# Tail MLP stage reworked (the aggregate's W1 product, the b3 bias and the residual add), and the slots of the message-pass schedule moved

A Trainium2 kernel in raw Bass, reviewed for correctness before it was run.

## The reference

~~~python
import numpy as np
import jax
import jax.numpy as jnp
def _softmax(x, axis=-1):
    return jax.nn.softmax(x, axis=axis)
def _gelu(x):
    return jax.nn.gelu(x, approximate=True)
def _silu(x):
    return jax.nn.silu(x)
def _sigmoid(x):
    return jax.nn.sigmoid(x)
def _layernorm(x, axis=-1, eps=1e-05):
    m = jnp.mean(x, axis=axis, keepdims=True)
    v = jnp.var(x, axis=axis, keepdims=True)
    return (x - m) / jnp.sqrt(v + eps)
def _scatter_add(tgt, idx, src, axis=0):
    return tgt.at[idx].add(src)
def _segment_sum(src, seg, n):
    return jax.ops.segment_sum(src, seg, n)
kernel_name = 'mk_gnn_preln_d2_gnn_r8_fe1c5e'
def setup_inputs(seed: int=0):
    np.random.seed(seed)
    _w = jnp.asarray
    def _rec_inputs():
        import jax
        import jax.numpy as jnp
        _gk = jax.random.key(seed)
        x = -0.0003713 + 1 * jax.random.normal(jax.random.fold_in(_gk, 1), (6250, 128), jnp.float32)
        _s = jax.random.randint(jax.random.fold_in(_gk, 2), (100000,), 0, 6250, jnp.int32)
        _d = jax.random.randint(jax.random.fold_in(_gk, 3), (100000,), 0, 6250, jnp.int32)
        _loop = jnp.arange(6250, dtype=jnp.int32)
        src = jnp.concatenate([_s, _d, _loop])
        dst = jnp.concatenate([_d, _s, _loop])
        _o = jnp.argsort(dst, stable=True)
        src = src[_o]
        dst = dst[_o]
        edge_attr_128 = 9.41057e-06 + 1 * jax.random.normal(jax.random.fold_in(_gk, 13), (206250, 128), jnp.float32)
        return (x, src, dst, edge_attr_128)
    x, src, dst, edge_attr_128 = _rec_inputs()
    def _L0_gnn_setup():
        import jax, jax.numpy as jnp
        import numpy as np
        N_NODES = 12500
        N_EDGES = 200000
        D_IN = 128
        D_OUT = 128
        BN_EPS = 1e-05
        key = jax.random.key(seed)
        ks = jax.random.split(key, 6)
        X = jax.random.normal(ks[0], (N_NODES, D_IN), dtype=jnp.float32)
        W = jax.random.normal(ks[1], (D_OUT, D_IN), dtype=jnp.float32) * (1.0 / np.sqrt(D_IN))
        b = jax.random.normal(ks[2], (D_OUT,), dtype=jnp.float32) * 0.01
        gamma = jnp.ones((D_OUT,), dtype=jnp.float32)
        beta = jnp.zeros((D_OUT,), dtype=jnp.float32)
        src = jax.random.randint(ks[3], (N_EDGES,), 0, N_NODES, dtype=jnp.int64 if jax.config.read('jax_enable_x64') else jnp.int32)
        dst = jax.random.randint(ks[4], (N_EDGES,), 0, N_NODES, dtype=jnp.int64 if jax.config.read('jax_enable_x64') else jnp.int32)
        return {'X': X, 'W': W, 'b': b, 'gamma': gamma, 'beta': beta, 'src': src, 'dst': dst}
    _L0_gnn_all = _L0_gnn_setup()
    _L0_gnn_in = {k: v for k, v in _L0_gnn_all.items() if k in ('W', 'b', 'gamma', 'beta')}
    del _L0_gnn_all
    def _L1_gnn_setup():
        import jax, jax.numpy as jnp
        import numpy as np
        N_NODES = 12500
        N_EDGES = 200000
        N_GRAPHS = 64
        D_X = 128
        D_E = 128
        D_U = 128
        HIDDEN = 128
        OUT = 128
        IN_SIZE = D_X + D_E + D_U
        key = jax.random.key(seed)
        ks = jax.random.split(key, 10)
        x = jax.random.normal(ks[0], (N_NODES, D_X), dtype=jnp.float32)
        edge_index = jax.random.randint(ks[1], (2, N_EDGES), 0, N_NODES, dtype=jnp.int64)
        edge_attr = jax.random.normal(ks[2], (N_EDGES, D_E), dtype=jnp.float32)
        u = jax.random.normal(ks[3], (N_GRAPHS, D_U), dtype=jnp.float32)
        batch = jnp.sort(jax.random.randint(ks[4], (N_NODES,), 0, N_GRAPHS, dtype=jnp.int64))
        W1 = jax.random.normal(ks[5], (IN_SIZE, HIDDEN), dtype=jnp.float32) * (1.0 / np.sqrt(IN_SIZE))
        b1 = jnp.zeros((HIDDEN,), dtype=jnp.float32)
        W2 = jax.random.normal(ks[6], (HIDDEN, HIDDEN), dtype=jnp.float32) * (1.0 / np.sqrt(HIDDEN))
        b2 = jnp.zeros((HIDDEN,), dtype=jnp.float32)
        W3 = jax.random.normal(ks[7], (HIDDEN, OUT), dtype=jnp.float32) * (1.0 / np.sqrt(HIDDEN))
        b3 = jnp.zeros((OUT,), dtype=jnp.float32)
        return {'x': x, 'edge_index': edge_index, 'edge_attr': edge_attr, 'u': u, 'batch': batch, 'W1': W1, 'b1': b1, 'W2': W2, 'b2': b2, 'W3': W3, 'b3': b3}
    _L1_gnn_all = _L1_gnn_setup()
    _L1_gnn_in = {k: v for k, v in _L1_gnn_all.items() if k in ('u', 'W1', 'b1', 'W2', 'b2', 'W3', 'b3')}
    del _L1_gnn_all
    return {'x': x, 'src': src, 'dst': dst, 'edge_attr_128': edge_attr_128, 'L0_gnn_W': _L0_gnn_in['W'], 'L0_gnn_b': _L0_gnn_in['b'], 'L0_gnn_gamma': _L0_gnn_in['gamma'], 'L0_gnn_beta': _L0_gnn_in['beta'], 'L1_gnn_u': _L1_gnn_in['u'], 'L1_gnn_W1': _L1_gnn_in['W1'], 'L1_gnn_b1': _L1_gnn_in['b1'], 'L1_gnn_W2': _L1_gnn_in['W2'], 'L1_gnn_b2': _L1_gnn_in['b2'], 'L1_gnn_W3': _L1_gnn_in['W3'], 'L1_gnn_b3': _L1_gnn_in['b3']}
def reference(x, src, dst, edge_attr_128, L0_gnn_W, L0_gnn_b, L0_gnn_gamma, L0_gnn_beta, L1_gnn_u, L1_gnn_W1, L1_gnn_b1, L1_gnn_W2, L1_gnn_b2, L1_gnn_W3, L1_gnn_b3):
    import jax
    import jax.numpy as jnp
    def _L0_gnn_ref(X, W, b, gamma, beta, src, dst):
        import jax, jax.numpy as jnp
        import numpy as np
        N_NODES = 12500
        N_EDGES = 200000
        D_IN = 128
        D_OUT = 128
        BN_EPS = 1e-05
        H = X @ W.T + b
        mu = jnp.mean(H, axis=0)
        var = jnp.mean(jnp.square(H - mu), axis=0)
        H = (H - mu) * jax.lax.rsqrt(var + BN_EPS) * gamma + beta
        n = X.shape[0]
        ones = jnp.ones(dst.shape, dtype=H.dtype)
        deg_hat = 1.0 + jax.ops.segment_sum(ones, dst, num_segments=n)
        dinv = jax.lax.rsqrt(deg_hat)
        norm = dinv[src] * dinv[dst]
        msg = H[src] * norm[:, None]
        out = jax.ops.segment_sum(msg, dst, num_segments=n)
        out = out + H * (dinv * dinv)[:, None]
        return jax.nn.relu(out)
    def _L1_gnn_ref(x, edge_index, edge_attr, u, batch, W1, b1, W2, b2, W3, b3):
        import jax, jax.numpy as jnp
        import numpy as np
        N_NODES = 12500
        N_EDGES = 200000
        N_GRAPHS = 64
        D_X = 128
        D_E = 128
        D_U = 128
        HIDDEN = 128
        OUT = 128
        IN_SIZE = D_X + D_E + D_U
        edge_dst = edge_index[1]
        agg = jax.ops.segment_sum(edge_attr, edge_dst, num_segments=x.shape[0])
        model_in = jnp.concatenate([x, agg, u[batch]], axis=1)
        h = jax.nn.relu(model_in @ W1 + b1)
        h = jax.nn.relu(h @ W2 + b2)
        return h @ W3 + b3
    edge_index = jnp.stack([src, dst])
    batch0 = jnp.zeros((6250,), jnp.int32)
    h = jnp.maximum(_layernorm(x, axis=-1), 0.0)
    x = x + _L0_gnn_ref(h, L0_gnn_W, L0_gnn_b, L0_gnn_gamma, L0_gnn_beta, src, dst)
    h = jnp.maximum(_layernorm(x, axis=-1), 0.0)
    x = x + _L1_gnn_ref(h, edge_index, edge_attr_128, L1_gnn_u, batch0, L1_gnn_W1, L1_gnn_b1, L1_gnn_W2, L1_gnn_b2, L1_gnn_W3, L1_gnn_b3)
    return x
_drawn_inputs = setup_inputs
def setup_inputs(seed=0):
    import zlib
    import numpy as np
    out = dict(_drawn_inputs(seed))
    spreads = {'L0_gnn_gamma': (1.0, 0.6),
     'L0_gnn_beta': (0.0, 0.1),
     'L1_gnn_b1': (0.0, 0.345),
     'L1_gnn_b2': (0.0, 0.1),
     'L1_gnn_b3': (0.0, 0.1)}
    factors = {'L0_gnn_b': 8.0}
    for name, (base, spread) in spreads.items():
        noise = np.random.default_rng([zlib.crc32(name.encode()), seed]).standard_normal(out[name].shape)
        drawn = base * np.exp(spread * noise) if base else spread * noise
        out[name] = jnp.asarray(drawn.astype(out[name].dtype))
    for name, factor in factors.items():
        out[name] = (out[name] * factor).astype(out[name].dtype)
    return out
~~~

## The kernel before

This version passed the check below.

Parts that the change does not touch are left out, as marked.

~~~python
from contextlib import ExitStack
import concourse.bass as bass
from concourse import mybir
F32 = mybir.dt.float32
F32R = mybir.dt.float32r
BF16 = mybir.dt.bfloat16
F16 = mybir.dt.float16
I32 = mybir.dt.int32
ALU = mybir.AluOpType
ACT = mybir.ActivationFunctionType
AX = mybir.AxisListType
P = 128
TILE = 128
GT = 4
W = 24
WT = 6
CG = 5
CT = CG * GT
CP = CG * W
WC = 96
DPI = 2
NG1 = 8
NG2 = DPI * CG
NGS = NG1 + NG2
HOTS = 4
ATTRS = 6
GATHERS = 4
EPS = 1e-5
TABLE = F16
NOWHERE = 1.0e6
FAR = NOWHERE / 4
def gnn_kernel(nc, x, src, dst, edge_attr, w_gcn, b_gcn, gamma, beta, u, w1, b1, w2, b2, w3, b3, out):
    N, D = x.shape
    E = src.shape[0]
    assert D == P and WT * CT == CP <= P
    NC = 512
    BC = NC // P
    NB = -(-N // P)
    CHUNKS = -(-NB // BC)
    FB = N // P
    TAILN = N - FB * P
    GE = GT * TILE
    FULL = E // GE
    OVER = (FULL + 1) * GE - E
    STEPS = -(-(FULL + 1) // NGS)
    NG = STEPS * NGS
    GG = STEPS * NG1
    DG = NG - GG
    DCH = DG // CG
    DT = DG * GT
    COUNTED = 9 * CG
    DS = -(-(FULL + 1) // COUNTED)
    NGP = -(-max(NG, DS * COUNTED) // CG) * CG
    FIVES = NGP // CG
    RC = -(-NG // P)
    RD = GG // P
    AW = N + WC
    KEYS = NB * WT
    assert E % GE and FB == NB - 1 == (CHUNKS - 1) * BC and AW >= NB * P and NB <= P
    assert 3 * RC * GE <= NB * P and RC * P <= 512 and KEYS <= 512
    assert NGS % ATTRS == 0 and NG1 % GATHERS == 0
    def width(c):
        return min(BC, NB - c * BC)
    table = nc.dram_tensor("scaled_h_table", (NB * P, P), F32, kind="Internal").ap()
    src_rows = src[0:FULL * GE].rearrange("(g e) -> g e", e=GE)
# ... lines 66 to 73 left out
    with ExitStack() as ctx:
        def sb(name, shape, dt=F32, scope=ctx):
            return scope.enter_context(nc.sbuf_tensor(name, shape, dt))
        def bank(name, shape, scope):
            return scope.enter_context(nc.psum_tensor(name, shape, F32))
        def sem(name, scope):
            return scope.enter_context(nc.semaphore(name))
# ... lines 81 to 88 left out
        table_sb = sb("table_sb", [P, NB, 2, P], F32R)
        acc = sb("acc", [P, 2, AW])
        mean = sb("mean", [P, NB])
        var = sb("var", [P, NB])
# ... lines 93 to 109 left out
        iota_lo = sb("iota_lo", [P, P], F16)
        iota_key = sb("iota_key", [P, KEYS], F16)
        ident = sb("ident", [P, P])
        ones_row = sb("ones_row", [1, P])
        ones_col = sb("ones_col", [P, 1], BF16)
        eps_col = sb("eps_col", [P, 1])
        w1_sb = sb("w1_sb", [P, 3, P])
        w2_sb = sb("w2_sb", [P, P])
        w3_sb = sb("w3_sb", [P, P])
        b3_row = sb("b3_row", [1, P])
        cols = sb("cols", [P, 6])
        B_GCN, GAMMA, BETA, B1, B2, U = (cols[:, k:k + 1] for k in range(6))
        b1u = sb("b1u", [P, 1])
        bn = sb("bn", [P, 8])
        def layer_norm_stats(v, link, stats, var_ready, root_ready, norm_ready):
            m0, m1, s0, s1 = stats[:, :, 1], stats[:, :, 4], stats[:, :, 2], stats[:, :, 5]
            v.tensor_tensor(mean[:], m0, m1, ALU.add)
            v.tensor_tensor(shift[:], m0, m1, ALU.subtract)
            link(v.tensor_tensor(rstd[:], s0, s1, ALU.add))
# ... lines 129 to 139 left out
        linear = ExitStack()
        space = acc[:].rearrange("p a n -> p (a n)")
        xs = space[:, 0:NB * P].rearrange("p (b f) -> p b f", f=P)
        wg_t = sb("wg_t", [P, P], scope=linear)
        h_ring = sb("h_ring", [P, 2, BC, P], scope=linear)
        ht_ring = sb("ht_ring", [P, 2, NC], scope=linear)
        sums = sb("sums", [P, 2, CHUNKS + 1], scope=linear)
        with ExitStack() as scope:
# ... lines 148 to 171 left out
            turn = [bank(f"turn{k}", [P, GT, P], scope) for k in range(2)]
            ps_turn = [bank(f"ps_turn{k}", [P, BC, P], scope) for k in range(2)]
            ps_lin = [bank(f"ps_lin{k}", [P, NC], scope) for k in range(2)]
            ps_row = bank("ps_row", [P, 512], scope)
            ps_small = bank("ps_small", [P, 512], scope)
            (x_in, dst_in, src_in, last_in, w_in, dst_cast, src_cast, last_put, zeroed, ident_ok, consts, turned,
             dst_read, src_read, limits, rows_t, spread, spread_read, dve_step, var_ok, root_ok, norm_ok,
             w_turned, wg_ready, b1u_done) = (sem(n, scope) for n in
                  "x_in dst_in src_in last_in w_in dst_cast src_cast last_put zeroed ident_ok consts turned "
                  "dst_read src_read limits rows_t spread spread_read ln_step var_ok root_ok norm_ok "
                  "w_turned wg_ready b1u_done".split())
            W_LOADS = 11
            CONSTS = 8
            def rows(c):
                return min(P, FULL + 1 - c * P)
            turns = [("dst", c, True) for c in range(RC)] + [("dst", c, False) for c in range(RD, RC)]
            DST_TURNS = len(turns)
            turns += [("src", c, True) for c in range(RD + 1)] + [("src", c, False) for c in range(RD, RC)]
            def dense_part(c):
                first = max(0, GG - c * P)
                return first, c * P + first - GG
            with nc.Block() as block:
                @block.sync
                def _(sp):
# ... lines 196 to 201 left out
                    sp.dma_start(raw_last[:], dst_last).then_inc(last_in, 16)
                    sp.dma_start(xs[:, 0:FB, :], x_full).then_inc(x_in, 16)
                    sp.wait_ge(zeroed, 1)
                    sp.dma_start(xs[0:TAILN, FB, :], x[FB * P:N, :]).then_inc(x_in, 16)
                    sp.dma_start(w_raw[:], w_gcn).then_inc(w_in, 16)
                    for k, vec in enumerate((b_gcn, gamma, beta, b1, b2)):
                        sp.dma_start(cols[:, k:k + 1], vec.rearrange("(p a) -> p a", a=1)).then_inc(w_in, 16)
                    sp.dma_start(U, u[0:1, :].rearrange("a p -> p a")).then_inc(w_in, 16)
                    sp.dma_start(w1_sb[:], w1.rearrange("(k p) n -> p k n", p=P)).then_inc(w_in, 16)
                    sp.dma_start(w2_sb[:], w2).then_inc(w_in, 16)
                    sp.dma_start(w3_sb[:], w3).then_inc(w_in, 16)
                    sp.dma_start(b3_row[:], b3.rearrange("(a n) -> a n", a=1)).then_inc(w_in, 16)
                    sp.wait_ge(dst_cast, 2)
                    sp.dma_start(edge_f[last:last + 1, RC - 1, :], last_f[:]).then_inc(last_put, 16)
                    load_rows(src_rows, src_in)
                    sp.dma_start(raw[last:last + 1, RC - 1, :], src_last).then_inc(src_in, 16)
                    sp.wait_ge(last_put, 16)
                    sp.wait_ge(src_in, 16 * (RC + 1))
                @block.gpsimd
                def _(pool):
                    pool.memset(xs[:, FB:NB, :], 0.0).then_inc(zeroed, 1)
                    pool.memset(ident[:], 0.0).then_inc(consts, 1)
                    pool.wait_ge(consts, 1)
                    pool.affine_select(out=ident[:], in_=ident[:], compare_op=ALU.not_equal, fill=1.0, base=0,
                                       pattern=[[-1, P]], channel_multiplier=1).then_inc(ident_ok, 1)
                    for target, pattern in ((iota_c, [[1, WC]]), (iota_lo, [[1, P]]), (iota_key, [[1, KEYS]]),
                                            (nodes_row, [[0, CT], [1, WT]]), (wide_nodes_row, [[0, CG], [1, W]])):
                        pool.iota(target[:], pattern, base=0, channel_multiplier=0,
                                  allow_small_or_imprecise_dtypes=True).then_inc(consts, 1)
                    pool.memset(ones_row[:], 1.0).then_inc(consts, 1)
                    pool.memset(ones_col[:], 1.0).then_inc(consts, 1)
                    pool.wait_ge(consts, CONSTS)
                @block.vector
                def _(v):
# ... lines 236 to 334 left out
                    SPREADS = -(-DT // 512)
# ... lines 336 to 362 left out
                def _(act):
# ... lines 364 to 369 left out
                    for t in range(DST_TURNS, len(turns)):
# ... lines 371 to 375 left out
                        else:
                            first, place = dense_part(c)
                            n = rows(c)
                            target = lo_int[:, place:place + n - first, :]
                        act.copy(target.rearrange("p g t -> p t g"), turn[t % 2][:, :, first:n]).then_inc(src_read, 1)
                    act.wait_ge(var_ok, 1)
                    act.activation(rstd[:], var[:], ACT.Sqrt, bias=eps_col[:]).then_inc(root_ok, 1)
                @block.tensor
                def _(pe):
# ... lines 385 to 437 left out
                    pe.matmul(ps_small[0:CP, 0:DCH], nodes_row[:], ones_row[:, 0:DCH], start=False, stop=True)\
                      .then_inc(spread, 1)
                    pe.wait_ge(w_in, 16 * W_LOADS)
                    pe.wait_ge(spread_read, -(-DT // 512) + 1)
                    pe.transpose(ps_small[:, 128:256], w_raw[:], ident[:]).then_inc(w_turned, 1)
# ... lines 443 to 445 left out
                    pe.wait_ge(wg_ready, 1)
                    pe.matmul(ps_small[:, 448:449], w1_sb[:, 2, :], U, start=True, stop=True).then_inc(b1u_done, 1)
        span = nc.values_load(span_int[0:1, 0:1], min_val=0, max_val=N * (W // WT))
        chunk_span = nc.values_load(span_int[0:1, 1:2], min_val=0, max_val=N)
# ... lines 450 to 455 left out
        with ExitStack() as scope:
            QS = COUNTED // CG
# ... lines 458 to 476 left out
            def degree_pass(with_linear):
# ... lines 478 to 490 left out
                with nc.Block() as block:
# ... lines 492 to 530 left out
                    if with_linear:
                        @block.scalar
                        def _(act):
                            link = chained(act, bn_step)
                            for c in range(CHUNKS + 2):
# ... lines 536 to 550 left out
                                if c >= 2:
                                    k = c - 2
                                    act.wait_ge(lin_ready, k + 1)
                                    act.activation(h_t[:, k * NC:min(N, (k + 1) * NC)],
                                                   ps_lin[k % 2][:, 0:min(N, (k + 1) * NC) - k * NC], ACT.Identity,
                                                   bias=B_GCN, accum_out=sums[:, 0, k:k + 1]).then_inc(lin_saved, 1)
                            act.wait_ge(lin_saved, CHUNKS)
                            link(act.activation(sums[:, 0, 0:CHUNKS], sums[:, 0, 0:CHUNKS], ACT.Identity,
# ... lines 559 to 568 left out
                    def _(pe):
# ... lines 570 to 584 left out
                        def count(s, b, reuse):
# ... lines 586 to 592 left out
                            ins.then_inc(counted, 1)
                        def place(s, b, first=False, last=False):
                            pe.wait_ge(weighed, s + 1)
                            for k in range(QS):
# ... lines 597 to 610 left out
                        else:
                            count(0, 0, False)
                            count(1, 1, False)
                            place(0, 0, first=True)
                            count(2, 0, True)
# ... lines 616 to 626 left out
            with nc.If(passes > 1):
                with nc.Fori(1, passes):
                    degree_pass(False)
            with nc.Fori(0, passes):
                with nc.Block() as block:
# ... lines 632 to 634 left out
        with ExitStack() as scope:
            broot_ok, bn_link = (sem(n, scope) for n in ("broot_ok", "bn_link"))
            with nc.Block() as block:
                @block.scalar
                def _(act):
                    act.activation(bn[:, 2:3], bn[:, 1:2], ACT.Sqrt, bias=eps_col[:]).then_inc(broot_ok, 1)
                @block.vector
                def _(v):
# ... lines 643 to 651 left out
        with ExitStack() as scope:
            row_ring = sb("row_ring", [P, 2, BC, P], scope=scope)
            ps_rows = [bank(f"ps_rows{k}", [P, BC, P], scope) for k in range(2)]
            deg_root, dinv_ok, h_back, row_ready, high_ready, low_ready = (
                sem(n, scope) for n in ("deg_root", "dinv_ok", "h_back", "row_ready", "high_ready",
                                        "low_ready"))
            row_out = [sem(f"row_out{k}", scope) for k in range(2)]
            with nc.Block() as block:
                @block.gpsimd
                def _(pool):
                    pool.memset(acc[:], 0.0)
                @block.tensor
                def _(pe):
                    for c in range(CHUNKS):
                        if c >= 2:
                            pe.wait_ge(row_ready, c - 1)
                        for k in range(width(c)):
                            b = c * BC + k
                            ins = pe.transpose(ps_rows[c % 2][:, k, :], h_t[:, b * P:(b + 1) * P], ident[:])
                        ins.then_inc(h_back, 1)
                @block.scalar
                def _(act):
                    act.activation(dinv[:], dinv[:], ACT.Sqrt, bias=1.0).then_inc(deg_root, 1)
                    for c in range(CHUNKS):
                        n = width(c)
                        act.wait_ge(row_ready, c + 1)
                        act.copy(table_sb[:, c * BC:c * BC + n, 0, :], row_ring[:, c % 2, 0:n, :])\
                           .then_inc(high_ready, 1)
                @block.vector
                def _(v):
# ... lines 682 to 684 left out
                    def low_part(c):
                        n = width(c)
                        v.wait_ge(high_ready, c + 1)
                        v.tensor_tensor(table_sb[:, c * BC:c * BC + n, 1, :], row_ring[:, c % 2, 0:n, :],
                                        table_sb[:, c * BC:c * BC + n, 0, :].bitcast(F32), ALU.subtract)\
                         .then_inc(low_ready, 1)
                    for c in range(CHUNKS):
                        n = width(c)
                        if c >= 2:
                            v.wait_ge(row_out[c % 2], 16 * (c // 2))
                            v.wait_ge(low_ready, c - 1)
                        v.wait_ge(h_back, c + 1)
                        v.tensor_tensor(row_ring[:, c % 2, 0:n, :], ps_rows[c % 2][:, 0:n, :],
                                        dinv[:, c * BC:c * BC + n].unsqueeze(2).to_broadcast([P, n, P]), ALU.mult)\
                         .then_inc(row_ready, 1)
                        if c >= 1:
# ... lines 701 to 703 left out
                def _(sp):
                    for c in range(CHUNKS):
                        n = width(c)
                        sp.wait_ge(row_ready, c + 1)
                        sp.dma_start(table_blocks[:, c * BC:c * BC + n, :], row_ring[:, c % 2, 0:n, :])\
                          .then_inc(row_out[c % 2], 16)
                    for k in range(2):
                        sp.wait_ge(row_out[k], 16 * ((CHUNKS - k + 1) // 2))
        early.close()
        PHASE = ["g", "e", "g", "e", "c", "e", "g", "e", "g", "e"]
        SLOTS = [0, 2, 4, 6, 8, 9, 11, 13, 15, 16]
        ITEMS = PHASE * DPI
        NI = len(ITEMS)
        AT = [CT * (j // len(PHASE)) + SLOTS[j % len(PHASE)] for j in range(NI)]
        LAG = 3
        ATTR = [j for j in range(NI) if ITEMS[j] != "c"]
        GATH = [j for j in range(NI) if ITEMS[j] == "g"]
        DENSE = [j for j in range(NI) if ITEMS[j] == "e"]
        CHNK = [j for j in range(NI) if ITEMS[j] == "c"]
        PARTS = [b for b in range(2, CT)]
        BLOCKS_AT = {q: range(NB * k // len(PARTS), NB * (k + 1) // len(PARTS)) for k, q in enumerate(PARTS)}
        def start_of(j):
            return (GATH.index(j) if j in GATH else NG1 + DENSE.index(j) if j in DENSE else NGS + CHNK.index(j))
        def group_of(j, s):
            return s * NG1 + GATH.index(j) if j in GATH else GG + s * NG2 + DENSE.index(j)
        with ExitStack() as scope:
            counts_sb = [sb(f"counts_sb{k}", [P, NB, CP], F32R, scope) for k in range(2)]
            lo_hot = sb("lo_hot", [P, HOTS, P], BF16, scope)
            key_hot = sb("key_hot", [P, HOTS, KEYS], BF16, scope)
# ... lines 733 to 742 left out
            tile_moved, moved, hot_ready, built, saved, multiplied, low_saved, product_ready, index_ready, \
                item_hot, gathers_open = (
                sem(n, scope) for n in ("tile_moved", "moved", "hot_ready", "built", "saved", "multiplied",
                                        "low_saved", "product_ready", "index_ready", "item_hot",
                                        "gathers_open"))
            attr_in = [sem(f"attr_in{k}", scope) for k in range(ATTRS)]
            gather_in = [sem(f"gather_in{k}", scope) for k in range(NG1)]
            summed = [sem(f"summed{j}", scope) for j in range(NI)]
            added = [sem(f"added{j}", scope) for j in range(NI)]
            per_pass = (moved, hot_ready, built, saved, multiplied, low_saved, product_ready, index_ready,
                        gathers_open,
# ... lines 754 to 772 left out
            with nc.Fori(0, passes):
# ... lines 774 to 792 left out
                with nc.Fori(0, chunk_passes):
# ... lines 794 to 805 left out
                    with nc.Block() as block:
# ... lines 807 to 826 left out
                        @block.gpsimd
                        def _(pool):
                            def step(s):
                                for k in range(NG1):
                                    pool.wait_ge(index_ready, s * NG1 + k + 1)
                                    if k >= GATHERS:
                                        pool.wait_ge(summed[GATH[k - GATHERS]], s + 1)
                                    else:
                                        need(pool, summed[GATH[k - GATHERS]], s)
                                    pool.sem_inc(gathers_open, 1)
                                    for t in range(GT):
# ... lines 838 to 845 left out
                        def _(act):
                            def next_index(s, k):
                                need(act, gather_in[k], s * 16 * GT)
                                g = src_t[:, bass.ds(s * NG1 + k, 1), :].rearrange("p a t -> p (a t)")
                                act.copy(index[:, k, :], g).then_inc(index_ready, 1)
                            def save_product(s, phase):
                                need(act, multiplied, s * DPI + phase - 1)
# ... lines 853 to 855 left out
                            def step(s):
                                for pair in range(DPI * CT // 2):
                                    phase, q = divmod(2 * pair, CT)
                                    act.wait_ge(built, s * DPI * CT + 2 * pair + 2)
                                    if q == 0:
                                        need(act, multiplied, s * DPI + phase - 1)
# ... lines 862 to 945 left out
                        def _(pe):
                            def multiply(s, phase, blocks):
                                b = 1 - phase
                                if blocks[0] == 0:
                                    pe.wait_ge(saved, (s * DPI + phase) * (CT // 2))
                                    need(pe, product_ready, s * DPI + phase - 2)
                                for h in blocks:
# ... lines 953 to 978 left out
                            def step(s):
                                zero = isinstance(s, int) and s == 0
                                for q in range(DPI * CT):
                                    phase, slot = divmod(q, CT)
                                    if q % 2 == 0:
                                        need(pe, saved, s * (DPI * CT // 2) + q // 2 - 1)
                                    pe.wait_ge(hot_ready, s * DPI * CT + q + 1)
                                    pe.matmul(ps_counts[q // 2 % 2][:, q % 2, 0:KEYS], lo_hot[:, q % HOTS, :],
                                              key_hot[:, q % HOTS, :], start=True, stop=True).then_inc(built, 1)
                                    if slot in BLOCKS_AT and not (zero and phase == 0):
                                        multiply(s, phase, BLOCKS_AT[slot])
                                    if q in AT:
                                        j = AT.index(q)
# ... lines 992 to 1008 left out
        with ExitStack() as scope:
            def ring(name):
                return sb(name, [P, 2, NC], scope=scope)
            xs = sb("xs2", [P, NB, P], scope=scope)
            stats = sb("stats2", [P, NB, 6], scope=scope)
            self_ring, conv_ring, relu_ring, h2_ring, h2t_ring, z1_ring, z2_ring, y_ring = (
                ring(n) for n in ("self_ring", "conv_ring", "relu_ring", "h2_ring", "h2t_ring", "z1_ring", "z2_ring",
                                  "y_ring"))
            ps_turn, ps_1, ps_2, ps_3 = ([bank(f"ps_{n}{k}", [P, NC], scope) for k in range(2)]
                                         for n in ("t", "one", "two", "three"))
            (zeroed, self_ready, conv_turned, conv_ready, relu_ready, x1_ready, var_ok, root_ok, norm_ok, dve_step,
             h2_ready, h2_turned, h2t_ready, m1_ready, z1_ready, m2_ready, z2_ready, m3_ready, y_ready) = (
                sem(f"mlp_{n}", scope) for n in
                "zeroed self_ready conv_turned conv_ready relu_ready x1_ready var_ok root_ok norm_ok dve_step "
                "h2_ready h2_turned h2t_ready m1_ready z1_ready m2_ready z2_ready m3_ready y_ready".split())
            x_in = [sem(f"mlp_x_in{c}", scope) for c in range(CHUNKS)]
            y_out = [sem(f"y_out{k}", scope) for k in range(2)]
            def chunk(rows_of, c):
                return rows_of[:, c * BC:c * BC + width(c), :].rearrange("p b f -> p (b f)")
            def slot(buffers, c):
                return buffers[:, c % 2, 0:width(c) * P]
            with nc.Block() as block:
                @block.sync
                def _(sp):
                    for c in range(CHUNKS - 1):
                        sp.dma_start(xs[:, c * BC:(c + 1) * BC, :], x_full[:, c * BC:(c + 1) * BC, :])\
                          .then_inc(x_in[c], 16)
                    sp.wait_ge(zeroed, 1)
                    sp.dma_start(xs[0:TAILN, FB, :], x[FB * P:N, :]).then_inc(x_in[CHUNKS - 1], 16)
                    for c in range(CHUNKS):
                        sp.wait_ge(y_ready, c + 1)
                        rows_of = y_ring[:, c % 2, :].rearrange("p (b f) -> p b f", b=BC)
                        if c < CHUNKS - 1:
                            sp.dma_start(out_full[:, c * BC:(c + 1) * BC, :], rows_of).then_inc(y_out[c % 2], 16)
                        else:
                            sp.dma_start(out[FB * P:N, :], rows_of[0:TAILN, 0, :]).then_inc(y_out[c % 2], 16)
                    for k in range(2):
                        sp.wait_ge(y_out[k], 16 * ((CHUNKS - k + 1) // 2))
                @block.gpsimd
                def _(pool):
                    pool.memset(xs[:, FB, :], 0.0).then_inc(zeroed, 1)
                    for c in range(CHUNKS):
                        n = width(c)
                        if c >= 2:
                            pool.wait_ge(conv_ready, c - 1)
                        parts = table_sb[:, c * BC:c * BC + n, :, :].bitcast(F32)
                        pool.tensor_tensor(slot(self_ring, c).rearrange("p (b f) -> p b f", b=n), parts[:, :, 0, :],
                                           parts[:, :, 1, :], ALU.add).then_inc(self_ready, 1)
                @block.vector
                def _(v):
                    link = chained(v, dve_step)
                    def add_conv(c):
                        v.wait_ge(x_in[c], 16)
                        v.wait_ge(relu_ready, c + 1)
                        v.tensor_tensor(chunk(xs, c), slot(relu_ring, c), chunk(xs, c), ALU.add).then_inc(x1_ready, 1)
                        v.wait_ge(x1_ready, c + 1)
                        for b in range(c * BC, c * BC + width(c)):
                            ins = v.bn_stats(stats[:, b, :], xs[:, b, :])
                        return ins
                    for c in range(CHUNKS):
                        v.wait_ge(self_ready, c + 1)
                        v.wait_ge(conv_turned, c + 1)
                        if c >= 2:
                            v.wait_ge(relu_ready, c - 1)
                        v.tensor_tensor(slot(conv_ring, c), ps_turn[c % 2][:, 0:width(c) * P], slot(self_ring, c),
                                        ALU.add).then_inc(conv_ready, 1)
                        if c >= 1:
                            add_conv(c - 1)
                    link(add_conv(CHUNKS - 1))
                    layer_norm_stats(v, link, stats, var_ok, root_ok, norm_ok)
                    for s in range(CHUNKS + 3):
                        if s < CHUNKS:
                            v.wait_ge(h2_turned, s + 1)
                            if s >= 2:
                                v.wait_ge(m1_ready, s - 1)
                            v.tensor_copy(slot(h2t_ring, s), ps_turn[s % 2][:, 0:width(s) * P]).then_inc(h2t_ready, 1)
                        if s >= 3:
                            c = s - 3
                            v.wait_ge(m3_ready, c + 1)
                            if c >= 2:
                                v.wait_ge(y_out[c % 2], 16 * (c // 2))
                            v.tensor_tensor(slot(y_ring, c), ps_3[c % 2][:, 0:width(c) * P], chunk(xs, c), ALU.add)\
                             .then_inc(y_ready, 1)
                @block.scalar
                def _(act):
                    for c in range(CHUNKS):
                        act.wait_ge(conv_ready, c + 1)
                        if c >= 2:
                            act.wait_ge(x1_ready, c - 1)
                        for k in range(width(c)):
                            b = c * BC + k
                            part = slice(k * P, (k + 1) * P)
                            ins = act.activation(relu_ring[:, c % 2, part], conv_ring[:, c % 2, part], ACT.Relu,
                                                 scale=dinv[:, b:b + 1])
                        ins.then_inc(relu_ready, 1)
                    act.wait_ge(var_ok, 1)
                    act.activation(rstd[:], var[:], ACT.Sqrt, bias=eps_col[:]).then_inc(root_ok, 1)
                    act.wait_ge(norm_ok, 1)
                    for s in range(CHUNKS + 2):
                        if s < CHUNKS:
                            if s >= 2:
                                act.wait_ge(h2_turned, s - 1)
                            for k in range(width(s)):
                                n = s * BC + k
                                ins = act.activation(h2_ring[:, s % 2, k * P:(k + 1) * P], xs[:, n, :], ACT.Relu,
                                                     scale=rstd[:, n:n + 1], bias=shift[:, n:n + 1])
                            ins.then_inc(h2_ready, 1)
                        if 1 <= s <= CHUNKS:
                            c = s - 1
                            act.wait_ge(m1_ready, c + 1)
                            if c >= 2:
                                act.wait_ge(m2_ready, c - 1)
                            act.activation(slot(z1_ring, c), ps_1[c % 2][:, 0:width(c) * P], ACT.Relu, bias=b1u[:])\
                               .then_inc(z1_ready, 1)
                        if s >= 2:
                            c = s - 2
                            act.wait_ge(m2_ready, c + 1)
                            if c >= 2:
                                act.wait_ge(m3_ready, c - 1)
                            act.activation(slot(z2_ring, c), ps_2[c % 2][:, 0:width(c) * P], ACT.Relu, bias=B2)\
                               .then_inc(z2_ready, 1)
                @block.tensor
                def _(pe):
                    for c in range(CHUNKS):
                        if c >= 2:
                            pe.wait_ge(conv_ready, c - 1)
                        for k in range(width(c)):
                            b = c * BC + k
                            ins = pe.transpose(ps_turn[c % 2][:, k * P:(k + 1) * P], acc[:, 0, b * P:(b + 1) * P],
                                               ident[:])
                        ins.then_inc(conv_turned, 1)
                    pe.wait_ge(conv_ready, CHUNKS)
                    for s in range(CHUNKS + 3):
                        if s < CHUNKS:
                            pe.wait_ge(h2_ready, s + 1)
                            if s >= 2:
                                pe.wait_ge(h2t_ready, s - 1)
                            for k in range(width(s)):
                                part = slice(k * P, (k + 1) * P)
                                ins = pe.transpose(ps_turn[s % 2][:, part], h2_ring[:, s % 2, part], ident[:])
                            ins.then_inc(h2_turned, 1)
                        if 1 <= s <= CHUNKS:
                            c = s - 1
                            n = width(c) * P
                            pe.wait_ge(h2t_ready, c + 1)
                            if c >= 2:
                                pe.wait_ge(z1_ready, c - 1)
                            pe.matmul(ps_1[c % 2][:, 0:n], w1_sb[:, 0, :], slot(h2t_ring, c), start=True, stop=False)
                            pe.matmul(ps_1[c % 2][:, 0:n], w1_sb[:, 1, :], acc[:, 1, c * NC:c * NC + n],
                                      start=False, stop=True).then_inc(m1_ready, 1)
                        if 2 <= s <= CHUNKS + 1:
                            c = s - 2
                            pe.wait_ge(z1_ready, c + 1)
                            if c >= 2:
                                pe.wait_ge(z2_ready, c - 1)
                            pe.matmul(ps_2[c % 2][:, 0:width(c) * P], w2_sb[:], slot(z1_ring, c), start=True,
                                      stop=True).then_inc(m2_ready, 1)
                        if s >= 3:
                            c = s - 3
                            pe.wait_ge(z2_ready, c + 1)
                            if c >= 2:
                                pe.wait_ge(y_ready, c - 1)
                            for k in range(width(c)):
                                part = slice(k * P, (k + 1) * P)
                                pe.matmul(ps_3[c % 2][:, part], z2_ring[:, c % 2, part], w3_sb[:], start=True,
                                          stop=False)
                                ins = pe.matmul(ps_3[c % 2][:, part], ones_row[:], b3_row[:], start=False, stop=True)
                            ins.then_inc(m3_ready, 1)
_INS = ['x', 'src', 'dst', 'edge_attr_128', 'L0_gnn_W', 'L0_gnn_b', 'L0_gnn_gamma', 'L0_gnn_beta', 'L1_gnn_u',
        'L1_gnn_W1', 'L1_gnn_b1', 'L1_gnn_W2', 'L1_gnn_b2', 'L1_gnn_W3', 'L1_gnn_b3']
_OUTS = [((6250, 128), 'float32')]
def kernel(**inputs):
    import numpy as _np
    import concourse.bacc as _bacc
    from concourse import mybir as _mybir
    from concourse.bass_utils import run_bass_kernel_spmd as _run
    nc = _bacc.Bacc("TRN2", target_bir_lowering=False, num_devices=1)
    arrays, args = {}, []
    for name in _INS:
        a = _np.ascontiguousarray(inputs[name])
        arrays[f"in_{name}_dram"] = a
        args.append(nc.dram_tensor(f"in_{name}_dram", a.shape, _mybir.dt.from_np(a.dtype), kind="ExternalInput").ap())
    for i, (shape, dtype) in enumerate(_OUTS):
        dt = _mybir.dt.from_np(_np.dtype(dtype))
        args.append(nc.dram_tensor(f"out_{i}_dram", shape, dt, kind="ExternalOutput").ap())
# ... lines 1194 to 1198 left out
~~~

## The change

The change takes matmul work off the critical second half of the last block. The aggregate's product with the second third of W1 is computed while the convolution chunks are being turned, and is stored in place in `acc[:, 1]`. VectorE then adds it to the h2 product into `agg_ring`. The b3 bias is no longer a rank-one matmul per block: it is loaded broadcast into `b3_rows`, and GpSimd adds it to the residual in `x3_ring`. In the message pass, three items of each phase move one slot later among its 20 slots, and the count multiply starts one slot later.

~~~diff
--- before.py
+++ after.py
@@ -115,9 +115,8 @@
         eps_col = sb("eps_col", [P, 1])
         w1_sb = sb("w1_sb", [P, 3, P])
         w2_sb = sb("w2_sb", [P, P])
         w3_sb = sb("w3_sb", [P, P])
-        b3_row = sb("b3_row", [1, P])
         cols = sb("cols", [P, 6])
         B_GCN, GAMMA, BETA, B1, B2, U = (cols[:, k:k + 1] for k in range(6))
         b1u = sb("b1u", [P, 1])
         bn = sb("bn", [P, 8])
@@ -179,9 +178,9 @@
              w_turned, wg_ready, b1u_done) = (sem(n, scope) for n in
                   "x_in dst_in src_in last_in w_in dst_cast src_cast last_put zeroed ident_ok consts turned "
                   "dst_read src_read limits rows_t spread spread_read ln_step var_ok root_ok norm_ok "
                   "w_turned wg_ready b1u_done".split())
-            W_LOADS = 11
+            W_LOADS = 10
             CONSTS = 8
             def rows(c):
                 return min(P, FULL + 1 - c * P)
             turns = [("dst", c, True) for c in range(RC)] + [("dst", c, False) for c in range(RD, RC)]
@@ -209,9 +208,8 @@
                     sp.dma_start(U, u[0:1, :].rearrange("a p -> p a")).then_inc(w_in, 16)
                     sp.dma_start(w1_sb[:], w1.rearrange("(k p) n -> p k n", p=P)).then_inc(w_in, 16)
                     sp.dma_start(w2_sb[:], w2).then_inc(w_in, 16)
                     sp.dma_start(w3_sb[:], w3).then_inc(w_in, 16)
-                    sp.dma_start(b3_row[:], b3.rearrange("(a n) -> a n", a=1)).then_inc(w_in, 16)
                     sp.wait_ge(dst_cast, 2)
                     sp.dma_start(edge_f[last:last + 1, RC - 1, :], last_f[:]).then_inc(last_put, 16)
                     load_rows(src_rows, src_in)
                     sp.dma_start(raw[last:last + 1, RC - 1, :], src_last).then_inc(src_in, 16)
@@ -710,18 +708,18 @@
                     for k in range(2):
                         sp.wait_ge(row_out[k], 16 * ((CHUNKS - k + 1) // 2))
         early.close()
         PHASE = ["g", "e", "g", "e", "c", "e", "g", "e", "g", "e"]
-        SLOTS = [0, 2, 4, 6, 8, 9, 11, 13, 15, 16]
+        SLOTS = [0, 2, 4, 6, 8, 10, 12, 14, 15, 16]
         ITEMS = PHASE * DPI
         NI = len(ITEMS)
         AT = [CT * (j // len(PHASE)) + SLOTS[j % len(PHASE)] for j in range(NI)]
         LAG = 3
         ATTR = [j for j in range(NI) if ITEMS[j] != "c"]
         GATH = [j for j in range(NI) if ITEMS[j] == "g"]
         DENSE = [j for j in range(NI) if ITEMS[j] == "e"]
         CHNK = [j for j in range(NI) if ITEMS[j] == "c"]
-        PARTS = [b for b in range(2, CT)]
+        PARTS = [b for b in range(3, CT)]
         BLOCKS_AT = {q: range(NB * k // len(PARTS), NB * (k + 1) // len(PARTS)) for k, q in enumerate(PARTS)}
         def start_of(j):
             return (GATH.index(j) if j in GATH else NG1 + DENSE.index(j) if j in DENSE else NGS + CHNK.index(j))
         def group_of(j, s):
@@ -1022,8 +1020,12 @@
                 "zeroed self_ready conv_turned conv_ready relu_ready x1_ready var_ok root_ok norm_ok dve_step "
                 "h2_ready h2_turned h2t_ready m1_ready z1_ready m2_ready z2_ready m3_ready y_ready".split())
             x_in = [sem(f"mlp_x_in{c}", scope) for c in range(CHUNKS)]
             y_out = [sem(f"y_out{k}", scope) for k in range(2)]
+            b3_rows = sb("b3_rows", [P, P], scope=scope)
+            agg_ring, x3_ring = ring("agg_ring"), ring("x3_ring")
+            b3_in, agg_ready, agg_saved, sum_ready, x3_ready = (
+                sem(f"mlp_{n}", scope) for n in "b3_in agg_ready agg_saved sum_ready x3_ready".split())
             def chunk(rows_of, c):
                 return rows_of[:, c * BC:c * BC + width(c), :].rearrange("p b f -> p (b f)")
             def slot(buffers, c):
                 return buffers[:, c % 2, 0:width(c) * P]
@@ -1034,8 +1036,10 @@
                         sp.dma_start(xs[:, c * BC:(c + 1) * BC, :], x_full[:, c * BC:(c + 1) * BC, :])\
                           .then_inc(x_in[c], 16)
                     sp.wait_ge(zeroed, 1)
                     sp.dma_start(xs[0:TAILN, FB, :], x[FB * P:N, :]).then_inc(x_in[CHUNKS - 1], 16)
+                    sp.dma_start(b3_rows[:], b3.rearrange("(a n) -> a n", a=1).to_broadcast([P, P]))\
+                      .then_inc(b3_in, 16)
                     for c in range(CHUNKS):
                         sp.wait_ge(y_ready, c + 1)
                         rows_of = y_ring[:, c % 2, :].rearrange("p (b f) -> p b f", b=BC)
                         if c < CHUNKS - 1:
@@ -1053,8 +1057,18 @@
                             pool.wait_ge(conv_ready, c - 1)
                         parts = table_sb[:, c * BC:c * BC + n, :, :].bitcast(F32)
                         pool.tensor_tensor(slot(self_ring, c).rearrange("p (b f) -> p b f", b=n), parts[:, :, 0, :],
                                            parts[:, :, 1, :], ALU.add).then_inc(self_ready, 1)
+                    pool.wait_ge(b3_in, 16)
+                    pool.wait_ge(x1_ready, CHUNKS)
+                    for c in range(CHUNKS):
+                        n = width(c)
+                        if c >= 2:
+                            pool.wait_ge(y_ready, c - 1)
+                        pool.tensor_tensor(slot(x3_ring, c).rearrange("p (b f) -> p b f", b=n),
+                                           xs[:, c * BC:c * BC + n, :],
+                                           b3_rows[:].unsqueeze(1).to_broadcast([P, n, P]), ALU.add)\
+                            .then_inc(x3_ready, 1)
                 @block.vector
                 def _(v):
                     link = chained(v, dve_step)
                     def add_conv(c):
@@ -1081,14 +1095,23 @@
                             v.wait_ge(h2_turned, s + 1)
                             if s >= 2:
                                 v.wait_ge(m1_ready, s - 1)
                             v.tensor_copy(slot(h2t_ring, s), ps_turn[s % 2][:, 0:width(s) * P]).then_inc(h2t_ready, 1)
+                        if 1 <= s <= CHUNKS:
+                            c = s - 1
+                            v.wait_ge(m1_ready, c + 1)
+                            v.wait_ge(agg_saved, CHUNKS)
+                            if c >= 2:
+                                v.wait_ge(z1_ready, c - 1)
+                            v.tensor_tensor(slot(agg_ring, c), ps_1[c % 2][:, 0:width(c) * P],
+                                            acc[:, 1, c * NC:c * NC + width(c) * P], ALU.add).then_inc(sum_ready, 1)
                         if s >= 3:
                             c = s - 3
                             v.wait_ge(m3_ready, c + 1)
+                            v.wait_ge(x3_ready, c + 1)
                             if c >= 2:
                                 v.wait_ge(y_out[c % 2], 16 * (c // 2))
-                            v.tensor_tensor(slot(y_ring, c), ps_3[c % 2][:, 0:width(c) * P], chunk(xs, c), ALU.add)\
+                            v.tensor_tensor(slot(y_ring, c), ps_3[c % 2][:, 0:width(c) * P], slot(x3_ring, c), ALU.add)\
                              .then_inc(y_ready, 1)
                 @block.scalar
                 def _(act):
                     for c in range(CHUNKS):
@@ -1100,8 +1123,11 @@
                             part = slice(k * P, (k + 1) * P)
                             ins = act.activation(relu_ring[:, c % 2, part], conv_ring[:, c % 2, part], ACT.Relu,
                                                  scale=dinv[:, b:b + 1])
                         ins.then_inc(relu_ready, 1)
+                        act.wait_ge(agg_ready, c + 1)
+                        n = width(c) * P
+                        act.copy(acc[:, 1, c * NC:c * NC + n], ps_2[c % 2][:, 0:n]).then_inc(agg_saved, 1)
                     act.wait_ge(var_ok, 1)
                     act.activation(rstd[:], var[:], ACT.Sqrt, bias=eps_col[:]).then_inc(root_ok, 1)
                     act.wait_ge(norm_ok, 1)
                     for s in range(CHUNKS + 2):
@@ -1114,12 +1140,12 @@
                                                      scale=rstd[:, n:n + 1], bias=shift[:, n:n + 1])
                             ins.then_inc(h2_ready, 1)
                         if 1 <= s <= CHUNKS:
                             c = s - 1
-                            act.wait_ge(m1_ready, c + 1)
+                            act.wait_ge(sum_ready, c + 1)
                             if c >= 2:
                                 act.wait_ge(m2_ready, c - 1)
-                            act.activation(slot(z1_ring, c), ps_1[c % 2][:, 0:width(c) * P], ACT.Relu, bias=b1u[:])\
+                            act.activation(slot(z1_ring, c), slot(agg_ring, c), ACT.Relu, bias=b1u[:])\
                                .then_inc(z1_ready, 1)
                         if s >= 2:
                             c = s - 2
                             act.wait_ge(m2_ready, c + 1)
@@ -1136,9 +1162,15 @@
                             b = c * BC + k
                             ins = pe.transpose(ps_turn[c % 2][:, k * P:(k + 1) * P], acc[:, 0, b * P:(b + 1) * P],
                                                ident[:])
                         ins.then_inc(conv_turned, 1)
+                        n = width(c) * P
+                        if c >= 2:
+                            pe.wait_ge(agg_saved, c - 1)
+                        pe.matmul(ps_2[c % 2][:, 0:n], w1_sb[:, 1, :], acc[:, 1, c * NC:c * NC + n], start=True,
+                                  stop=True).then_inc(agg_ready, 1)
                     pe.wait_ge(conv_ready, CHUNKS)
+                    pe.wait_ge(agg_saved, CHUNKS)
                     for s in range(CHUNKS + 3):
                         if s < CHUNKS:
                             pe.wait_ge(h2_ready, s + 1)
                             if s >= 2:
@@ -1151,12 +1183,11 @@
                             c = s - 1
                             n = width(c) * P
                             pe.wait_ge(h2t_ready, c + 1)
                             if c >= 2:
-                                pe.wait_ge(z1_ready, c - 1)
-                            pe.matmul(ps_1[c % 2][:, 0:n], w1_sb[:, 0, :], slot(h2t_ring, c), start=True, stop=False)
-                            pe.matmul(ps_1[c % 2][:, 0:n], w1_sb[:, 1, :], acc[:, 1, c * NC:c * NC + n],
-                                      start=False, stop=True).then_inc(m1_ready, 1)
+                                pe.wait_ge(sum_ready, c - 1)
+                            pe.matmul(ps_1[c % 2][:, 0:n], w1_sb[:, 0, :], slot(h2t_ring, c), start=True, stop=True)\
+                              .then_inc(m1_ready, 1)
                         if 2 <= s <= CHUNKS + 1:
                             c = s - 2
                             pe.wait_ge(z1_ready, c + 1)
                             if c >= 2:
@@ -1169,11 +1200,10 @@
                             if c >= 2:
                                 pe.wait_ge(y_ready, c - 1)
                             for k in range(width(c)):
                                 part = slice(k * P, (k + 1) * P)
-                                pe.matmul(ps_3[c % 2][:, part], z2_ring[:, c % 2, part], w3_sb[:], start=True,
-                                          stop=False)
-                                ins = pe.matmul(ps_3[c % 2][:, part], ones_row[:], b3_row[:], start=False, stop=True)
+                                ins = pe.matmul(ps_3[c % 2][:, part], z2_ring[:, c % 2, part], w3_sb[:], start=True,
+                                                stop=True)
                             ins.then_inc(m3_ready, 1)
 _INS = ['x', 'src', 'dst', 'edge_attr_128', 'L0_gnn_W', 'L0_gnn_b', 'L0_gnn_gamma', 'L0_gnn_beta', 'L1_gnn_u',
         'L1_gnn_W1', 'L1_gnn_b1', 'L1_gnn_W2', 'L1_gnn_b2', 'L1_gnn_W3', 'L1_gnn_b3']
 _OUTS = [((6250, 128), 'float32')]
~~~

## The check

The check is the build for the chip, then a run in the instruction-level simulator with its race detector on. The run must end, and the outputs must be finite and agree with the reference within bounds. The ways it can end:

A. it passes
B. a data race: two accesses to the same memory (SBUF, PSUM or DRAM) that nothing orders, a PSUM bank conflict among them
C. a semaphore race: a wait that different increments can meet, or an increment or clear that is not ordered with a wait and can change what the wait sees
D. deadlock or hang: instructions wait on each other for ever, whether the build finds the cycle, the simulator stops, or the run times out
E. NaN or inf turns up in an output or on the way
F. wrong values: finite, but they differ from the reference by more than the check allows
G. a read of memory that was never written or still holds another tile's data, or an access out of bounds
H. the build refuses the kernel: no space, an operand or instruction that the hardware rules do not allow, or a check of the builder such as low-precision accumulation
I. the chip stops the program with an error

## The review, before the run

Sizes: N = 6250, so NB = 49, CHUNKS = 13, `width` is 4 for chunks 0 to 11 and 1 for chunk 12. CT = 20 and AW = 6346.

**`acc[:, 1]` rewritten in place.** PE reads chunk c and increments `agg_ready`. ScalarE waits `act.wait_ge(agg_ready, c + 1)` before it copies over the same columns. PE's reads of later chunks and of `acc[:, 0]` are disjoint bytes. VectorE reads only after `v.wait_ge(agg_saved, CHUNKS)`. The last chunk ends at 6144 + 128 = 6272, below 6346, and the old matmul already read those columns.

**`ps_2` used twice.** In the first loop, PE's chunk c waits for `agg_saved` at c − 1, which covers the copy of chunk c − 2 from the same bank. `pe.wait_ge(agg_saved, CHUNKS)` separates this use from the second-loop use. Safe.

**Deadlock in the first loop.**
- PE at c needs ScalarE finished with c − 2.
- ScalarE at c − 2 needs PE's matmul c − 2 and `x1_ready` c − 3.
- VectorE at c needs `conv_turned` c + 1, and its `add_conv(c - 1)` needs the relu of c − 1, which follows ScalarE's copy of c − 2.

Every edge points to an earlier chunk or an earlier stage of the same chunk, so there is no cycle.

**`ps_1` and `agg_ring`.**
- PE's chunk c waits for `sum_ready` at c − 1, so VectorE has read c − 2.
- VectorE's chunk c waits for `z1_ready` at c − 1, so ScalarE has read `agg_ring` c − 2.
- ScalarE waits for `sum_ready` at c + 1.
- `h2t_ring` keeps its own direct wait on `m1_ready`.

**Deadlock in the second loop, at step s.**
- VectorE's sum of chunk s − 1 needs PE's first product of step s. That needs `h2t_ready` s, from VectorE step s − 1, and `sum_ready` s − 2.
- PE's second product needs `z1_ready` s − 1, from ScalarE step s − 1, which needs the sum of VectorE step s − 1.
- VectorE's y of chunk s − 3 needs PE's third product of step s, which needs `z2_ready` s − 2, from ScalarE step s − 1.

There is no cycle, and each of these semaphores gets 13 increments, the highest value that its waits ask for.

**`x3_ring`, `xs`, `b3_rows`.** GpSimd waits for `b3_in` 16 and `x1_ready` 13, so all writes to `xs` are done; later accesses are reads only. Slot reuse waits for `y_ready` c − 1, and VectorE waits for `x3_ready` c + 1. GpSimd touches SBUF only. The unused tail rows of `xs` are zeroed. The `b3` source is [1, 128] broadcast over 128 partitions, a repeated DRAM source, which is legal.

**`ps_3`.** Each 128-column part now has one matmul with start and stop. A start clears the bits of the bank, not the data, and nothing accumulates afterwards.

**Load count.** `w_raw`, five vectors, U, w1, w2 and w3 make 10, matching `W_LOADS = 10`. `CONSTS` stays 8 and `ones_row` is still needed and kept.

**Space.** The last scope gains two 4 KiB rings and 512 B, and comes to about 67 KiB over the persistent buffers. The message-pass scope has 47 KB of `counts_sb` plus its rings, so it is of a similar size. The PSUM tensors remain eight banks, and five more semaphores are no pressure.

**Slots.** The order of items is unchanged. Both "g" and "e" items already sat on even slots, so moving 9, 11 and 13 to 10, 12 and 14 brings no new parity. The last slot is still 16. PARTS now has 17 entries for 49 blocks: none is empty, the first begins at block 0 so the guarded wait in `multiply` still runs, and the last still falls in slot 19. Starting later only loosens the wait on `saved`.

The place that deserves the least trust is this schedule, because the item code of VectorE and ScalarE and the use of `LAG` are left out. Three items now sit on 14, 15 and 16. If adds trail by three slots, PE may have to wait for VectorE to reach slot 17; the four-deep hot ring allows that lead.

**Numerics.** Only the order of fp32 additions changes.

Chances: A 85%, B 4%, C 1%, D 4%, E 1%, F 1%, G 1%, H 3%, I 0%.

Forecast: A

## The result

The version passed the check.

## Which parts matter

Each of these was run through the same check:

- the change without its part at lines 1057 to 1090 (from `@block.vector`) of the kernel before: deadlocked ("DeadlockException: Deadlock detected! / simulate(): machine quiescent with 16 timeline(s) still parked — deadlock: /   core 0 I-6490: parked on SemWait { wait: SyncWait { sync_type: semaphore, id: 230, ant_name: Some("mlp_y_ready"), wait_mode: sem_ge_imm, wait_value: Some(1), wait_reg: None }, receive_overhead_ns: 0 }")
- the change without its part at lines 1104 to 1121 (from `act.wait_ge(var_ok, 1)`) of the kernel before: deadlocked ("DeadlockException: Deadlock detected! / simulate(): machine quiescent with 48 timeline(s) still parked — deadlock: /   core 0 I-6490: parked on SemWait { wait: SyncWait { sync_type: semaphore, id: 230, ant_name: Some("mlp_y_ready"), wait_mode: sem_ge_imm, wait_value: Some(1), wait_reg: None }, receive_overhead_ns: 0 }")

## Why

The shown code of the tail stage orders every new buffer, and each new semaphore gets as many increments as its waits ask for. The two part-removal runs show that the VectorE and ScalarE parts are needed together with the rest.

**The copy into `acc[:, 1]`.** PE reads chunk c and signals `agg_ready`. ScalarE waits at `act.wait_ge(agg_ready, c + 1)`, then writes the same columns from `ps_2`. PE may reuse a `ps_2` bank only after `pe.wait_ge(agg_saved, c - 1)`, so the copy of chunk c − 2 is finished. VectorE reads the stored products only after `v.wait_ge(agg_saved, CHUNKS)`.

`pe.wait_ge(agg_saved, CHUNKS)` is a second guard. The first second-loop write to `ps_2` already waits for `z1_ready`, which follows `sum_ready`, which follows VectorE's own `agg_saved` wait.

**`ps_1` and `agg_ring`.** The reader of `ps_1` moved from ScalarE to VectorE, and the reuse wait moved with it: `pe.wait_ge(sum_ready, c - 1)`. ScalarE now reads `agg_ring`, so VectorE gained `v.wait_ge(z1_ready, c - 1)`. That line is a second guard as well: at step c PE waits for `z1_ready` c − 1 before its second product, and only after that, at step c + 1, issues the first product of chunk c, whose `m1_ready` VectorE waits for. The new VectorE adds take one input from PSUM and one from SBUF. The Trainium skill's page "PSUM — Partial Sum Buffer" allows only one tensor input from PSUM.

**Progress.**
- Without the part from line 1057, ScalarE at s = 1 of its second loop signals `h2_ready` a second time, then waits for `sum_ready` 1, which nothing increments. PE at s = 2 then waits for `h2_ready` 3. No `y_ready` can follow, which agrees with the reported wait on `mlp_y_ready` for 1.
- Without the part from line 1104, PE at c = 2 of the first loop signals `conv_turned`, then waits for `agg_saved` 1, which nothing increments. The reported waiter is again `mlp_y_ready`.

The messages name only that last waiter; the earlier links are read from the code. With the parts in place, VectorE's sum at step s needs PE's first product of step s. That product needs `h2t_ready` from VectorE's step s − 1, so the chain always goes back.

**The bias.** GpSimd writes `x3_ring` after `b3_in` 16 and `x1_ready` 13, when `xs` is final. VectorE takes it after `v.wait_ge(x3_ready, c + 1)`, and a slot is reused after `y_ready` c − 1. Ten loads remain on `w_in`. Keeping `W_LOADS = 11` would have left PE waiting for 176 with only 160 to come (not run).

**Numbers.** The same fp32 terms are summed in another order. Each `ps_3` part now has one matmul with start and stop, so nothing depends on accumulation there.

**Schedule.** `PARTS` has 17 entries for 49 blocks. No range is empty, block 0 is first and slot 19 is last. The item code is largely left out and no part run isolates this piece, so for its values the pass of the whole version is the evidence.

**Not settled.** No single wait was removed alone. The line range of the first part does not say outright whether the GpSimd insertion just before `@block.vector` went with it; the loss of `sum_ready` stops the kernel either way. The difference between 16 and 48 parked timelines is not explained.

## On a chip

No chip run and no timing is shown, so neither the outcome on a chip nor any gain in speed is settled. The Trainium skill's page "PSUM — Partial Sum Buffer" says that two engines accessing one bank and quadrant at the same time raise an error, and the handovers of `ps_1`, `ps_2` and `ps_3` visible in the code are guarded by semaphores.

## The review in hindsight

The forecast was right. The step that decided it was the second-loop trace, which placed `sum_ready`, `z1_ready` and `z2_ready` in step order and found no cycle. The two deadlocks, read through the code, show that progress hangs on `sum_ready` and, in the first loop, on `agg_saved`.

Two statements were weaker than they sounded. "Starting later only loosens the wait on `saved`" was not worked out. At slot 2, `need(pe, saved, s * (DPI * CT // 2) + q // 2 - 1)` gives s·20 + phase·10, the value that `multiply` waits for. If `need` waits for its argument, that wait was already met at slot 2, so the move from slot 2 to slot 3 loosens nothing there.

"Five more semaphores are no pressure" had no count behind it. The deadlock messages give `mlp_y_ready` the id 230, and 20 semaphores are declared after it: 13 `x_in`, 2 `y_out` and the 5 new ones. If ids are handed out in order, which is not shown, the margin below 256 is small. Neither point changes the result.

## What to carry to other kernels

When the reader of a ring or a PSUM bank moves to another engine, move the reuse wait to the new reader's signal, and give any buffer put in between a wait of its own. Then follow the steps of all engines and check that each wait is met by an earlier step or an earlier stage. A new signal and its waits belong together: here, leaving out the part with the increments while the waits stayed stopped the whole kernel, and the reported waiter was the output DMA's wait, far from the missing increment.
